# A change to a kernel

A Trainium2 kernel in raw Bass. Each change is traced through the code before it is run; then its result is given, and at the end why.

## The inputs

From the reference program:

~~~python
kernel_name = 'mk_decoder_preln_d2_seqx_r8_8f3ab1'
~~~

The reference program's inputs, by name, type and shape:

~~~text
x: float32 [32, 128, 128]
ctx_1024: float32 [32, 77, 128]
L0_attn_W_attn: float32 [128, 384]
L0_attn_b_attn: float32 [384]
L0_attn_W_proj: float32 [128, 128]
L0_attn_b_proj: float32 [128]
L0_xattn_ln1_w: float32 [128]
L0_xattn_ln1_b: float32 [128]
L0_xattn_ln2_w: float32 [128]
L0_xattn_ln2_b: float32 [128]
L0_xattn_Wq: float32 [128, 1024]
L0_xattn_Wkv: float32 [128, 2048]
L0_xattn_Wo: float32 [1024, 128]
L0_ffn_w_gate: float32 [384, 128]
L0_ffn_w_up: float32 [384, 128]
L0_ffn_w_down: float32 [128, 384]
L1_attn_w_qkv: float32 [384, 128]
L1_attn_w_out: float32 [128, 128]
L1_attn_b_out: float32 [128]
L1_xattn_Wq: float32 [128, 128]
L1_xattn_bq: float32 [128]
L1_xattn_Wkv: float32 [128, 256]
L1_xattn_bkv: float32 [256]
L1_xattn_Wproj: float32 [128, 128]
L1_xattn_bproj: float32 [128]
L1_ffn_gate_w: float32 [64, 128]
L1_ffn_gate_bias: float32 [64]
L1_ffn_eg_w: float32 [64, 64, 128]
L1_ffn_eu_w: float32 [64, 64, 128]
L1_ffn_ed_w: float32 [64, 128, 64]
L1_ffn_sg_w: float32 [128, 128]
L1_ffn_su_w: float32 [128, 128]
L1_ffn_sd_w: float32 [128, 128]
~~~

## The kernel

This version passes the check below. Parts that the changes do not touch are left out, as marked.

~~~python
from contextlib import ExitStack
import concourse.bass as bass
import numpy as np
from concourse import mybir
F32 = mybir.dt.float32
BF16 = mybir.dt.bfloat16
F32R = mybir.dt.float32r
I16 = mybir.dt.int16
I32 = mybir.dt.int32
U16 = mybir.dt.uint16
ALU = mybir.AluOpType
ACT = mybir.ActivationFunctionType
AX = mybir.AxisListType
B, T, C, L = 32, 128, 128, 77
H, D = 16, 8
HC, NC = 4, 4
XH, XD = 16, 64
XC = XH // 2
EPS = 1e-5
MASKED = -1e30
class Names:
    pass
def wait(engine, semaphore, value):
    if isinstance(semaphore, Count):
        semaphore, value = semaphore.semaphore, value + semaphore.before
    if not isinstance(value, int) or value > 0:
        engine.wait_ge(semaphore, value)
def exists(b):
    return not isinstance(b, int) or 0 <= b < B
def tok(t, b):
    if isinstance(b, int):
        return t[:, b * 128:(b + 1) * 128]
    return t[:, bass.ds(b * 128, 128)]
def one(t, b, p=128):
    if isinstance(b, int):
        return t[0:p, b:b + 1]
    return t[0:p, bass.ds(b, 1)]
class Attention:
    def __init__(self, keys, cross, paired, first_value, split_weights, measures_context, causal, mask, wq, wk, wv, wo, bq, bk, bv, base):
        self.keys, self.cross, self.first_value, self.split_weights = keys, cross, first_value, split_weights
        self.paired, self.ahead = paired, 8 if paired else 6
        self.measures_context, self.causal, self.mask = measures_context, causal, mask
        self.columns = keys + keys % 2
        self.wq, self.wk, self.wv, self.wo = wq, wk, wv, wo
        self.bq, self.bk, self.bv, self.base = bq, bk, bv, base
# ... lines 46 to 51 stand in the diff
        return self.q_pack[:, b % SLOTS, c, :]
    def keys_of_heads(self, b, c):
        if self.paired:
            return self.k_diag[:, b // 2 % RING, :, c, self.columns * (b % 2):self.columns * (b % 2 + 1)]
# ... lines 56 to 61 stand in the diff
        return self.q_pack[DATA:128, b % SLOTS, :, :]
    def wait_loaded(self, engine, b):
        if self.paired:
            wait(engine, self.s.loaded[b // 2 % SLOTS], 80 * (b // 2 // SLOTS) + 80)
        else:
            wait(engine, self.s.loaded[b % SLOTS], 80 * (b // SLOTS) + 80)
class Count:
    def __init__(self, semaphore, before):
        self.semaphore, self.before = semaphore, before
class AttentionSemaphores:
    NAMES = ("normed", "based", "transposed", "inputs_t", "keyed", "queries", "keys", "query_lows", "key_lows",
             "packed", "valued", "values", "widened", "scores", "maxed", "max_t", "max_s",
             "scores_t", "exped", "selected", "weighted", "sums_s", "sums_t", "recips", "heads_out", "heads_t", "heads_s",
             "projected_out", "updated", "measured", "loaded0", "loaded1", "loaded2", "loaded3")
    def __init__(self, sem, stage):
        def count(name, total):
            return Count(sem[name], stage * total)
        self.normed = count("normed", B)
        self.based = count("based", B)
        self.transposed = count("transposed", B)
        self.inputs_t = count("inputs_t", B)
        self.keyed = count("keyed", B)
        self.queries = count("queries", B)
        self.keys = count("keys", B)
        self.query_lows = count("query_lows", B)
        self.key_lows = count("key_lows", B)
        self.packed = count("packed", 48 * B)
        self.loaded = [Count(sem[f"loaded{k}"], (0, 20 * B, 30 * B)[stage]) for k in range(SLOTS)]
        self.valued = count("valued", B)
        self.values = count("values", B)
        self.widened = count("widened", B)
        self.scores = count("scores", NC * B)
        self.maxed = count("maxed", NC * B)
        self.max_t = count("max_t", B)
        self.max_s = count("max_s", B)
        self.scores_t = count("scores_t", NC * B)
        self.exped = count("exped", NC * B)
        self.selected = Count(sem["selected"], (0, NC * B, 2 * NC * B)[stage])
        self.weighted = count("weighted", NC * B)
        self.sums_s = count("sums_s", B)
        self.sums_t = count("sums_t", B)
        self.recips = count("recips", B)
        self.heads_out = count("heads_out", B)
        self.heads_t = count("heads_t", B)
        self.heads_s = count("heads_s", B)
        self.projected_out = count("projected_out", B)
        self.updated = count("updated", B)
# ... lines 109 to 114 stand in the diff
ROWS = 32
FED = PARTS * PART
DATA = HC * FED
SUM = D
def place(a, b):
    if not isinstance(b, int) or 0 <= b < B:
        return a, b
    if b >= B and a.later is not None:
        return a.later, b - B
    if b < 0 and a.earlier is not None:
        return a.earlier, b + B
    return None
def over_sequences(body):
    for b in range(B):
        body(b, b % SLOTS)
def two(t, q):
    if isinstance(q, int):
        return t[:, q * 128:q * 128 + 256]
    return t[:, bass.ds(q * 128, 256)]
def save_rows(engine, m, a, places, v):
    for src, rows, part in places:
        view = src[:] if src in (m.q_lo, m.k_lo) else src[:].bitcast(F32)
        engine.dma_start(rows[v, :, PART * part:PART * part + PART].rearrange("j r c t -> (r c) j t"),
                         view[:, 0:rows.shape[-1]]).then_inc(a.s.packed.semaphore, 16)
def load_rows(engine, a, b):
    s, u, v = a.s, b % SLOTS, b // 2 % 2
    wait(engine, s.packed, 96 * (b // 2) + 96)
    wait(engine, s.scores_t, NC * (b - SLOTS) + NC)
    at = 128 * (b % 2)
    engine.dma_start(a.q_pack[0:DATA, u, :, :].bitcast(F32),
                     a.q_rows[v].rearrange("j r c t -> (j r) c t")[:, :, at:at + 128]).then_inc(s.loaded[u].semaphore, 16)
    for j in range(HC):
        engine.dma_start(a.k_diag[FED * j:FED * j + FED, u, j, :, :].bitcast(F32),
                         a.k_rows[v, j, :, :, at:at + a.columns]).then_inc(s.loaded[u].semaphore, 16)
def attention_tensor(pe, nc, m, a, tail=None, in_gap=None):
    def transpose_inputs(a, q, v, maxima_before):
        s = a.s
        wait(pe, s.normed, q + 2)
        wait(pe, s.values, q)
        wait(pe, s.max_s, maxima_before)
        for k in range(2):
            last = nc.tensor.transpose(m.front[:, 128 * k:128 * k + 128], m.xn[:, k, :], m.ident[:])
        if a.cross:
            wait(pe, s.keys, q)
# ... lines 159 to 162 left out
    def ask(a, q):
        wait(pe, a.s.inputs_t, q + 2)
        wait(pe, a.s.keys, q)
        nc.tensor.matmul(m.asked[:, 0:256], a.wq, m.xt[:], start=True, stop=True)
    def key(a, q):
        n = 2 * a.columns
        nc.tensor.matmul(m.asked[:, 256:256 + n], a.wk, m.ct[:, 0:n] if a.cross else m.xt[:], start=True, stop=True)\
            .then_inc(a.s.keyed.semaphore, 2)
    def value(a, q, maxima_before):
        wait(pe, a.s.values, q)
        wait(pe, a.s.max_s, maxima_before)
        kv_t = m.ct if a.cross else m.xt
        if a.first_value:
            for k in range(2):
                nc.tensor.matmul(m.front[:, 128 + k:129 + k], a.wv, m.xt[:, 128 * k:128 * k + 1],
                                 start=True, stop=True)
        for k in range(2):
            last = nc.tensor.matmul(m.front[0:a.keys, 256 + 128 * k:384 + 128 * k],
                                    kv_t[:, a.columns * k:a.columns * k + a.keys], a.wv, start=True, stop=True)
        last.then_inc(a.s.valued.semaphore, 2)
    def scores(a, b, u, c):
        s, j = a.s, NC * b + c
        if c == 0:
            a.wait_loaded(pe, b)
        wait(pe, s.maxed, j - 1)
        bank = m.score[c % 2][:, 0:HC * a.columns]
        if a.mask is not None:
            nc.tensor.matmul(bank, m.ident_b[:], a.mask(c), start=True, stop=False)
        nc.tensor.matmul(bank.rearrange("p (h k) -> p h k", h=HC), a.queries(b, c)[0:DATA], a.keys_of_heads(b, c)[0:DATA],
                         start=a.mask is None, stop=True)\
            .then_inc(s.scores.semaphore, 1)
    def transpose_maxima(a, b, values_before):
        wait(pe, a.s.maxed, NC * b + NC)
        wait(pe, a.s.values, values_before)
        nc.tensor.matmul(m.front[DATA:128, 0:128], m.nmx[:, b % 2].rearrange("p h k c -> p (h k c)").bitcast(F32), m.ident[:],
                         start=True, stop=True)\
            .then_inc(a.s.max_t.semaphore, 1)
    def scores_t(a, b, u, c):
        s, j = a.s, NC * b + c
        if c == 0:
            wait(pe, s.max_s, b + 1)
        wait(pe, s.exped, j - 1)
        bank = m.flip[c % 2]
        for h in range(HC):
            last = nc.tensor.matmul(bank[0:a.keys, 128 * h:128 * h + 128], a.keys_of_head(b, c, h),
                                    a.queries(b, c), start=True, stop=True)
        last.then_inc(s.scores_t.semaphore, 1)
    def weigh(a, b, u, c):
        s, j = a.s, NC * b + c
        wait(pe, s.selected if a.causal else s.exped, j + 1)
        if c == 0:
            wait(pe, s.sums_s, b)
# ... lines 215 to 221 stand in the diff
        wait(pe, a.s.sums_s, b + 1)
        wait(pe, a.s.updated, b)
        for c in range(NC):
            last = nc.tensor.transpose(m.back[:, 128 * c:128 * c + 128], m.ys[:, 128 * c:128 * c + 128], m.ident[:])
        last.then_inc(a.s.sums_t.semaphore, 1)
    def transpose_heads(a, b):
        wait(pe, a.s.heads_out, b + 1)
        nc.tensor.transpose(m.back[:, 0:128], m.o[:], m.ident[:]).then_inc(a.s.heads_t.semaphore, 1)
    def project_out(a, b):
        wait(pe, a.s.heads_s, b + 1)
        nc.tensor.matmul(m.back[:, 128:256], m.ot[:], a.wo, start=True, stop=True).then_inc(a.s.projected_out.semaphore, 1)
    def body(b, u):
# ... lines 234 to 245 stand in the diff
                scores_t(*place(a, b + 1), (u + 1) % SLOTS, 0)
            if c < NC - 1 and place(a, b + 2):
                scores(*place(a, b + 2), (u + 2) % SLOTS, c + 1)
            elif c == NC - 1 and place(a, b + 3):
                scores(*place(a, b + 3), (u + 3) % SLOTS, 0)
            if c == 0 and u % 2 == 0 and front:
                transpose_inputs(*front, (u + a.ahead) // 2 % 2, maxima_before)
            if c == 0 and u % 2 == 1 and front:
                value(*front, maxima_before)
            if c == 1 and before:
                transpose_sums(*before)
            if c == 2 and before:
                transpose_heads(*before)
            if c == 2 and u % 2 == 0 and front:
                ask(*front)
            if c == 3 and u % 2 == 0 and front:
                key(*front)
            if c == 3 and before:
                project_out(*before)
            if c == 3 and place(a, b + 2):
                owner, n = place(a, b + 2)
                done = b - u % 2 + a.ahead + 2 * (u % 2)
                transpose_maxima(owner, n, min(done, B) if isinstance(b, int) and a.later is None else done if owner is a else done - B)
            if tail is not None and isinstance(b, int):
                tail(b, c)
    def front(q, v, maxima_before):
        transpose_inputs(a, q, v, maxima_before)
        ask(a, q)
        key(a, q)
        value(a, q, maxima_before)
    def opening(n):
        if n in (3, 5):
            transpose_inputs(a, n - 3, (n - 3) // 2, 0)
        if n in (4, 6):
            ask(a, n - 4)
            key(a, n - 4)
            value(a, n - 4, 0)
    def run():
        front(4, 0, 0)
        for b in range(2):
            for c in range(NC):
                scores(a, b, b, c)
            wait(pe, a.s.max_s, b)
            transpose_maxima(a, b, 6)
        front(6, 1, 2)
        scores(a, 2, 2, 0)
        scores_t(a, 0, 0, 0)
        over_sequences(body)
    if a.earlier is None and a.paired:
        return opening, run
    def keep_busy(n):
        for _ in range(n):
            nc.tensor.matmul(m.mixed[:, 0:128], m.ident[:], m.ident[:], start=True, stop=True)
    if a.earlier is None:
        pe.wait_ge(m.s.weights, m.weights_in)
        keep_busy(16)
        front(0, 0, 0)
        front(2, 1, 0)
        front(4, 0, 0)
        pe.wait_ge(m.s.masks, m.masks_in)
        for b in range(2):
            for c in range(NC):
                scores(a, b, b, c)
            wait(pe, a.s.max_s, b)
            transpose_maxima(a, b, 6)
        scores(a, 2, 2, 0)
        pe.wait_ge(m.s.zeros, 4)
        pe.wait_ge(m.s.sloped, 16 * SLOTS + 16)
# ... lines 314 to 321 stand in the diff
        if in_gap is not None:
            in_gap(1)
        transpose_heads(a, B - 1)
        if in_gap is not None:
            in_gap(2)
        project_out(a, B - 1)
def attention_scalar(act, nc, m, a, fill_last=None, rest_roots=None, tail=None, in_gap=None):
    def copy_inputs(a, q):
        wait(act, a.s.transposed, q + 2)
        wait(act, a.s.valued, q)
        if a.cross:
            nc.scalar.copy(m.ct[:, 0:2 * a.columns].rearrange("p (k t) -> p k t", k=2),
                           m.asked[:, 0:256].rearrange("p (k t) -> p k t", k=2)[:, :, 0:a.columns])
        nc.scalar.copy(m.xt[:], m.front[:, 0:256]).then_inc(a.s.inputs_t.semaphore, 2)
    def query(a, q, high):
        if high:
            nc.scalar.activation(m.q_hi[:], m.asked[:, 0:256], ACT.Identity, bias=a.bq, scale=float(D) ** -0.5)\
                .then_inc(a.s.queries.semaphore, 2)
        else:
            wait(act, a.s.keyed, q + 2)
            wait(act, a.s.packed, 48 * q)
            nc.scalar.activation(m.q_lo[:], m.asked[:, 0:256], ACT.Identity, bias=a.bq, scale=float(D) ** -0.5)
    def key(a, q, high):
        n = 2 * a.columns
        if high:
            nc.scalar.activation(m.k_hi[:, 0:n], m.asked[:, 256:256 + n], ACT.Identity, bias=a.bk, scale=1.0)\
                .then_inc(a.s.keys.semaphore, 2)
        else:
            nc.scalar.activation(m.k_lo[:, 0:n], m.asked[:, 256:256 + n], ACT.Identity, bias=a.bk, scale=1.0)
    def save_key_highs(a, q):
        wait(act, a.s.keys, q + 2)
        save_rows(act, m, a, ((m.k_hi, a.k_rows, 0), (m.k_hi, a.k_rows, 1)), q // 2 % 2)
    def copy_maxima(a, b):
        wait(act, a.s.max_t, b + 1)
        nc.scalar.copy(a.maxima(b), m.front[DATA:128, 0:128].unsqueeze(1).broadcast_to([128 - DATA, NC, T]))\
            .then_inc(a.s.max_s.semaphore, 1)
# ... lines 358 to 365 stand in the diff
        wait(act, a.s.sums_t, b)
        nc.scalar.copy(m.ys[:], m.mixed[:]).then_inc(a.s.sums_s.semaphore, 1)
    def copy_heads(a, b):
        wait(act, a.s.heads_t, b + 1)
        wait(act, a.s.projected_out, b)
        extra = one(m.v0, b) if a.first_value else a.bv
        nc.scalar.activation(m.ot[:], m.back[:, 0:128], ACT.Identity, bias=extra, scale=1.0).then_inc(a.s.heads_s.semaphore, 1)
    def body(b, u):
        before, front = place(a, b - 1), place(a, b - u % 2 + a.ahead)
        for c in range(NC):
            exponentials(a, b, c)
            if c == 0 and place(a, b + 1) and not (b == 0 and a.earlier is None):
                copy_maxima(*place(a, b + 1))
            if c == 0 and before:
                copy_sums(*before)
            if c == 1 and u % 2 == 0 and front:
                copy_inputs(*front)
            if c == 0 and u % 2 == 1 and front:
                query(*front, high=False)
            if c == 1 and u % 2 == 1 and front:
                query(*front, high=True)
                key(*front, high=False)
            if c == 2 and u % 2 == 1 and front:
                key(*front, high=True)
                if not a.paired:
                    save_key_highs(*front)
            if c == 3 and before:
                copy_heads(*before)
            if tail is not None and isinstance(b, int):
                tail(b, c)
    def front(q):
        for high in (False, True):
            query(a, q, high)
        for high in (False, True):
            key(a, q, high)
    def opening():
        root_scalar(act, nc, m, m.s, 7, at=EARLY)
        copy_inputs(a, 0)
        front(0)
        copy_inputs(a, 2)
        front(2)
        copy_inputs(a, 4)
# ... lines 408 to 439 left out
def attention_vector(dve, nc, m, a, link, rest_statistics=None, rest_variances=None, rest_norms=None, tail=None, in_gap=None):
# ... lines 441 to 446 left out
    def values(a, q):
# ... lines 448 to 451 left out
        nc.vector.tensor_copy(two(a.v_store, q)[0:a.keys], m.front[0:a.keys, 256:512]).then_inc(a.s.values.semaphore, 2)
    def maxima(a, b, c):
# ... lines 454 to 457 left out
        nc.vector.tensor_reduce(m.nmx[:, b % 2, :, 0, c],
                                m.score[c % 2][:, 0:HC * a.columns].rearrange("p (h k) -> p h k", h=HC)[:, :, 0:a.keys],
# ... lines 460 to 479 left out
    def context_statistics(b):
        dve.wait_ge(m.s.ctx_in, 16 * SLOTS)
# ... lines 482 to 484 left out
    def body(b, u):
        for c in range(NC):
# ... lines 487 to 489 left out
            if c == 1 and a.measures_context and exists(b - SLOTS):
                context_statistics(b - SLOTS)
            if c == 3 and a.measures_context and isinstance(b, int) and b >= B - SLOTS:
# ... lines 493 to 543 left out
        values(a, 0)
        normalise(a, 4)
        values(a, 2)
        rest_statistics()
        values(a, 4)
        normalise(a, 6)
        for c in range(NC):
            maxima(a, 0, c)
        rest_variances()
        for c in range(NC):
            maxima(a, 1, c)
        rest_norms()
        maxima(a, 2, 0)
    over_sequences(body)
    if a.later is None:
        update(a, B - 2)
        statistics(a, B - 2)
        if in_gap is not None:
            in_gap()
        heads_out(a, B - 1)
        update(a, B - 1)
        statistics(a, B - 1)
        wait(dve, a.s.measured, B)
def attention_pool(pool, nc, m, a, fill_later=None, tail=None):
    def add_base(a, q):
        wait(pool, a.s.normed, q + 2)
        pair = two(m.x, q).rearrange("p (k c) -> p k c", k=2)
        nc.gpsimd.tensor_tensor(pair, pair, a.base.unsqueeze(1).broadcast_to([128, 2, C]), ALU.add)\
            .then_inc(a.s.based.semaphore, 2)
    def query_lows(a, q):
        wait(pool, a.s.queries, q + 2)
        nc.gpsimd.tensor_tensor(m.q_lo[:], m.q_lo[:], m.q_hi[:].bitcast(F32), ALU.subtract)\
            .then_inc(a.s.query_lows.semaphore, 2)
    def key_lows(a, q):
        wait(pool, a.s.keys, q + 2)
        n = 2 * a.columns
        nc.gpsimd.tensor_tensor(m.k_lo[:, 0:n], m.k_lo[:, 0:n], m.k_hi[:, 0:n].bitcast(F32), ALU.subtract)\
            .then_inc(a.s.key_lows.semaphore, 2)
    def widen_values(a, b, u):
        wait(pool, a.s.values, b + 1)
        wait(pool, a.s.weighted, NC * (b - 1))
        nc.gpsimd.tensor_copy(m.vx[0:a.keys, u % 2, :, 0:D],
# ... lines 586 to 592 stand in the diff
        if a.causal:
            select(b, 0)
        if place(a, b + 1):
            widen_values(*place(a, b + 1), u + 1)
        if a.causal:
            select(b, 1)
        if tail is not None:
            tail(b)
        if u % 2 == 1 and place(a, b - 1 + a.ahead):
            query_lows(*place(a, b - 1 + a.ahead))
        if a.causal:
            select(b, 2)
        if u % 2 == 1 and place(a, b - 1 + a.ahead):
            key_lows(*place(a, b - 1 + a.ahead))
        if a.causal:
            select(b, 3)
        if u % 2 == 1 and place(a, b + 1 + a.ahead):
            add_base(*place(a, b + 1 + a.ahead))
        if a.split_weights:
            split_experts(pool, nc, m, m.es, b, u % 2)
        if fill_later is not None:
            fill_later(b)
    if a.earlier is None:
        for q in range(0, a.ahead, 2):
            add_base(a, q)
            query_lows(a, q)
            key_lows(a, q)
        widen_values(a, 0, 0)
        add_base(a, a.ahead)
    over_sequences(body)
def attention_sync(sp, m, a, load_context=None, load_experts=None, load_more=None, load_slopes=None):
    def save_queries(a, q):
        v = q // 2 % 2
        wait(sp, a.s.query_lows, q + 2)
        if a.paired and q >= SLOTS:
            a.wait_loaded(sp, q - SLOTS)
        elif q == SLOTS:
            a.wait_loaded(sp, 0)
            a.wait_loaded(sp, 1)
        save_rows(sp, m, a, ((m.q_hi, a.q_rows, 0), (m.q_lo, a.q_rows, 1), (m.q_hi, a.q_rows, 2)), v)
    def save_keys(a, q):
        wait(sp, a.s.key_lows, q + 2)
# ... lines 635 to 642 left out
    def load_pair(a, p):
# ... lines 644 to 646 left out
        sp.dma_start(a.q_pack[0:DATA, p % RING, :, :, :].rearrange("r c k t -> r (c k t)").bitcast(F32),
                     a.q_rows[p % 2].rearrange("j r c t -> (j r) (c t)")).then_inc(s.loaded[p % SLOTS].semaphore, 16)
        for j in range(HC):
            sp.dma_start(a.k_diag[FED * j:FED * j + FED, p % RING, j, :, :].bitcast(F32), a.k_rows[p % 2, j])\
                .then_inc(s.loaded[p % SLOTS].semaphore, 16)
# ... lines 652 to 662 left out
    def by_sequences(b):
        if place(a, b + SLOTS):
            load_rows(sp, *place(a, b + SLOTS))
        if b % 2 == 1 and place(a, b - 1 + a.ahead):
            save_rest(*place(a, b - 1 + a.ahead))
    def by_pairs(b):
        if b % 2 == 1 and place(a, b + a.ahead + 1) and place(a, b + a.ahead + 1)[0].cross:
# ... lines 670 to 676 left out
    def save_highs_first(q):
# ... lines 678 to 680 left out
        wait(sp, a.s.keys, q + 2)
# ... lines 682 to 686 left out
    if a.earlier is None and a.paired:
# ... lines 688 to 690 left out
        save_queries(a, SLOTS)
        save_keys(a, SLOTS)
        load_pair(a, 2)
    elif a.earlier is None:
# ... lines 695 to 700 left out
        save_queries(a, SLOTS)
        save_keys(a, SLOTS)
# ... lines 703 to 710 left out
class WideSemaphores:
    def __init__(self, sem, stage):
# ... lines 713 to 725 left out
        self.probs = sem(f"{stage}_probs")
        self.probs_t = sem(f"{stage}_probs_t")
        self.probs_s = sem(f"{stage}_probs_s")
        self.weighted = sem(f"{stage}_weighted")
# ... lines 730 to 751 left out
def wide_tensor(pe, nc, m, s, first):
# ... lines 753 to 788 left out
    def transpose_probs(p, v, n):
        j, k = STEPS * p + n, n % 2
        pe.wait_ge(s.probs, j + 1)
        wait(pe, s.prob_lows, j - 1)
        for part in range(2):
            for h in range(2):
                at = 256 * part + 128 * h
                last = nc.tensor.transpose(m.flip[k][:, at:at + 128],
                                           m.pw[:, k, h, 128 * part:128 * part + 128], m.ident[:])
        last.then_inc(s.probs_t, 1)
    def weigh(p, v, n):
        j, c, k = STEPS * p + n, n // 2, n % 2
        if n == 0:
            pe.wait_ge(s.contexts, 2 * p + 2)
        if k == 0:
            wait(pe, s.head_lows, XC * p + c - 1)
        pe.wait_ge(s.prob_lows, j + 1)
        for part in range(2):
            keys = slice(256 * part, 256 * part + 256)
            last = in_parts(m.mix[c % 2][:, 256 * k:256 * k + 256], m.kv_hi[:, v, k, part, :], m.kv_lo[:, v, k, part, :],
                            m.pwt_hi[:, k, keys], m.pwt_lo[:, k, keys], part == 0, part == 1)
        last.then_inc(s.weighted, 1)
# ... lines 811 to 826 left out
    def body(p, v):
        for n in range(STEPS):
# ... lines 829 to 832 left out
            if pair_exists(after(p, v, n - 1)[0]):
                weigh(*after(p, v, n - 1))
# ... lines 835 to 852 left out
    def tail(b, c):
        if (b, c) == (27, 1):
            pe.wait_ge(m.s.products_in, m.product_loads)
            wait(pe, first.keys, B)
# ... lines 857 to 873 left out
    def run():
# ... lines 875 to 877 left out
        weigh(PAIRS - 1, 1, STEPS - 1)
# ... lines 879 to 881 left out
def wide_scalar(act, nc, m, s):
# ... lines 883 to 887 left out
    def exponentials(p, v, n):
        j, k = STEPS * p + n, n % 2
        act.wait_ge(s.maxed, j + 1)
        wait(act, s.probs, j - 1)
# ... lines 892 to 896 left out
    def copy_probs(p, v, n):
        j, k = STEPS * p + n, n % 2
        act.wait_ge(s.probs_t, j + 1)
        wait(act, s.weighted, j - 1)
        nc.scalar.copy(m.pwt_hi[:, k, :], m.flip[k][:]).then_inc(s.probs_s, 1)
    def copy_heads(p, v, c):
        act.wait_ge(s.weighted, STEPS * p + 2 * c + 2)
# ... lines 904 to 948 left out
def wide_vector(dve, nc, m, s, first, link):
# ... lines 950 to 972 left out
    def reciprocals(p, v, n):
        j, k = STEPS * p + n, n % 2
        dve.wait_ge(s.exped, j + 1)
        wait(dve, s.probs, j - 1)
        nc.vector.reciprocal(m.rw[:, k, :], m.sums[:, k, 0:2]).then_inc(s.summed, 1)
    def prob_lows(p, v, n):
        j, k = STEPS * p + n, n % 2
        dve.wait_ge(s.probs_s, j + 1)
        nc.vector.tensor_tensor(m.pwt_lo[:, k, :], m.flip[k][:], m.pwt_hi[:, k, :].bitcast(F32),
# ... lines 982 to 1092 left out
def wide_pool(pool, nc, m, s, first):
    def probabilities(p, v, n):
# ... lines 1095 to 1097 left out
        nc.gpsimd.tensor_tensor(m.pw[:, k, :, 0:KW], m.ew[:, k, :, :],
                                m.rw[:, k, :].unsqueeze(2).broadcast_to([128, 2, KW]), ALU.mult)\
            .then_inc(s.probs, 1)
# ... lines 1101 to 1103 left out
    def inputs(p, v, step):
# ... lines 1105 to 1108 left out
        elif step == 1:
            pool.wait_ge(s.scaled, 2 * p + 2)
            wait(pool, s.weighted, STEPS * (p - 1))
# ... lines 1112 to 1144 left out
    def run():
# ... lines 1146 to 1148 left out
        wait(pool, first.weighted, NC * B)
# ... lines 1150 to 1447 left out
def moe_tensor(pe, nc, m, s):
# ... lines 1449 to 1496 left out
    def body(g, u):
        before, after = group_exists(g - 1), group_exists(g + 1)
        for k in range(NT):
# ... lines 1500 to 1504 left out
            elif before:
                project_down(g - 1, k - LAG + NT)
            if k == 5 and before:
# ... lines 1508 to 1548 left out
def moe_scalar(act, nc, m, s):
# ... lines 1550 to 1574 left out
    def body(g, u):
        before, after = group_exists(g - 1), group_exists(g + 1)
        for k in range(NT):
            if k == LAG and before:
# ... lines 1579 to 1582 left out
            elif before:
# ... lines 1584 to 1610 left out
def moe_vector(dve, nc, m, s, cross, link):
# ... lines 1612 to 1706 left out
    def body(g, u):
        before, after = group_exists(g - 1), group_exists(g + 1)
        for k in range(NT):
# ... lines 1710 to 1712 left out
            elif before:
# ... lines 1714 to 1716 left out
            if k == 6 and before:
# ... lines 1718 to 1728 left out
    def tail(b, c):
        if 0 <= NC * (b - 23) + c < NORM_STEPS:
            wait(dve, cross.measured, 8)
            norm_alone(nc, m, link, m.stats, m.rstd, m.shift, 128, EARLY, NC * (b - 23) + c)
        if (b, c) == (26, 2):
            wait(dve, cross.packed, 48 * B)
# ... lines 1735 to 1773 left out
def moe_sync(sp, m, s, cross, out, x_view):
# ... lines 1775 to 1779 left out
    def load_share(g, u, k):
        if k == 0:
            sp.wait_ge(s.rows_saved, 32 * g + 32)
        if isinstance(g, int) and g == 0 and k < SHARES:
            wait(sp, cross.scores_t, NC * (B - 4 if k < 2 else B - 2))
# ... lines 1785 to 1922 left out
def program(nc, io, out):
    arena = ExitStack()
    with arena:
# ... lines 1926 to 1928 left out
            def sb(name, shape, dtype=F32):
                return stack.enter_context(nc.sbuf_tensor(name, shape, dtype))
# ... lines 1931 to 1934 left out
        sb = placer(arena)
# ... lines 1936 to 1957 left out
        m.causal = sb("causal", [128, HC * T], BF16)
        m.xn = sb("xn", [128, 2, C])
        m.cs = sb("cs", [128, 4, C])
        m.nmax = sb("nmax", [128, 2, HC])
# ... lines 1962 to 1990 left out
        with ExitStack() as part:
# ... lines 1992 to 1995 left out
            m.k_diag0 = over("k_diag0", [128, SLOTS, HC, NC, T], F32R)
            m.q_pack0 = over("q_pack0", [128, SLOTS, NC, T], F32R)
        with ExitStack() as part:
# ... lines 1999 to 2005 left out
            m.unused_attn0 = over("unused_attn0", [128, SLOTS * NC * (HC + 1) * T - 4 * 1024 - 2 * T])
# ... lines 2007 to 2012 left out
        with ExitStack() as part:
            over = placer(part)
            m.k_diag1 = over("k_diag1", [128, RING, HC, NC, 2 * T], F32R)
# ... lines 2016 to 2023 left out
        with ExitStack() as part:
            over = placer(part)
            m.unused = over("unused", [128, 2])
        with ExitStack() as part:
            over = placer(part)
            m.unused_front = over("unused_front", [128, NC * 2 * T])
            m.share_b = over("share_b", [128, SHARES, 512])
            m.ms = over("ms", [128, GB * E])
            m.w = over("w", [128, GB * E])
            m.share_t = over("share_t", [128, 256])
            m.gs = over("gs", [128, GB * EG])
            m.ga = over("ga", [128, GB * EG])
            m.ge = over("ge", [128, GB * EG])
            m.gp = over("gp", [128, GB * EG])
            m.gq = over("gq", [128, GB * EG])
            m.g8 = over("g8", [128, GB, 8])
            m.m8 = over("m8", [128, GB, 8])
            m.na = over("na", [128, GB])
            m.tw = over("tw", [128, GB])
            m.tx = over("tx", [128, GB])
            m.ty = over("ty", [128, GB])
        with ExitStack() as part:
            over = placer(part)
            m.q_pack2 = over("q_pack2", [128, RING, NC, 2, T], F32R)
        with ExitStack() as part:
            over = placer(part)
            m.g16 = over("g16", [128, 3, FT * QW], I16)
            m.u16 = over("u16", [128, 2, FT * QW], U16)
        m.score_hi = sb("score_hi", [128, XH, C], F32R)
        m.out_hi = sb("out_hi", [128, XH, C], F32R)
        with ExitStack() as part:
            over = placer(part)
            m.raw = over("raw", [128, 2, 3, 128])
        m.wug = sb("wug", [128, 2 * FT * C])
        m.wdn = sb("wdn", [128, FI])
        m.ys = sb("ys", [128, NC * T])
        m.o = sb("o", [128, C])
        m.ot = sb("ot", [128, T])
        with ExitStack() as part:
            over = placer(part)
            m.kv = over("kv", [128, 2, 2, 2, C])
            m.kvt_hi = over("kvt_hi", [128, 2, 2, T], F32R)
            m.pw = over("pw", [128, 2, 2, 256])
# ... lines 2067 to 2073 stand in the diff
            m.ew = over("ew", [128, 2, 2, KW])
        with ExitStack() as part:
            over = placer(part)
            m.rq = over("rq", [128, 2, 512])
            m.rqt = over("rqt", [128, 2, 512])
            m.up16 = over("up16", [128, FT * B * T], I16)
            m.sig = over("sig", [128, 2, FT * QW])
            m.wug_t = over("wug_t", [128, 2 * FT * C])
            m.wdn_t = over("wdn_t", [128, FI])
        with ExitStack() as part:
            over = placer(part)
            m.xg = over("xg", [128, GB, C])
            m.xf = over("xf", [128, 512])
            m.x_hi0 = over("x_hi0", [128, 512], F32R)
            m.x_hi1 = over("x_hi1", [128, 512], F32R)
            m.x_lo1 = over("x_lo1", [128, 512], F32R)
            m.sl = over("sl", [128, 2, 512])
            m.h = over("h", [128, 2, 512])
            m.h_hi = over("h_hi", [128, 3, 512], F32R)
            m.h_lo = over("h_lo", [128, 3, 512], F32R)
            m.sa = over("sa", [128, GB * E])
            m.se = over("se", [128, GB * E])
            m.sp = over("sp", [128, GB * E])
            m.sq = over("sq", [128, GB * E])
            m.yt = over("yt", [128, 512])
        m.x_hi, m.x_lo = (m.x_hi0, m.x_hi1), (m.x_lo0, m.x_lo1)
        m.q_hi = sb("q_hi", [128, 2 * T], F32R)
        m.q_lo = sb("q_lo", [128, 2 * T])
        m.k_hi = sb("k_hi", [128, 2 * T], F32R)
        m.k_lo = sb("k_lo", [128, 2 * T])
# ... lines 2104 to 2110 stand in the diff
            over = placer(part)
            m.v_store0 = over("v_store0", [128, B * C])
            m.unused_alibi = over("unused_alibi", [128, H * T], BF16)
            m.alibi = over("alibi", [128, H * T], BF16)
        with ExitStack() as part:
            over = placer(part)
            m.unused_values = over("unused_values", [128, B * C + H * T // 2])
            m.out_lo = over("out_lo", [128, XH, C], F32R)
            m.ca = over("ca", [128, 2, C])
        m.k_diag2 = sb("k_diag2", [128, RING, HC, NC, 2 * (L + L % 2)], F32R)
        m.bank = bank = [arena.enter_context(nc.psum_tensor(f"bank{i}", [128, 512], F32)) for i in range(8)]
        m.score, m.flip, m.front = bank[0:2], bank[2:4], bank[6]
        m.mix, m.ask, m.out, m.products = bank[4:6], bank[6], bank[7], bank[7]
        m.mixed, m.back, m.asked = bank[4], bank[5], bank[7]
        m.gate_bank, m.up_bank, m.h1, m.out_bank, m.misc = bank[0:2], bank[2:4], bank[4:6], bank[6], bank[7]
        m.s, m.es = Names(), Names()
        m.s.loaded = [sem(f"all_loaded{k}") for k in range(x_parts)]
        m.s.patterns = sem("all_patterns")
        m.s.weights = sem("all_weights")
        m.s.masks = sem("all_masks")
        m.s.scaled = sem("all_scaled")
        m.s.filled = sem("all_filled")
        m.s.sloped = sem("all_sloped")
        m.s.products_in = sem("all_products_in")
        m.s.affine_in = sem("all_affine_in")
        m.s.wide_in = sem("all_wide_in")
        m.s.ctx_in = sem("all_ctx_in")
        m.s.stats = sem("all_stats")
        m.s.quantised = sem("all_quantised")
        m.s.to_root = sem("all_to_root")
        m.s.rooted = sem("all_rooted")
        m.s.chain = sem("all_chain")
        m.s.zeros = sem("all_zeros")
        m.s.route = sem("all_route")
        m.s.stored = sem("all_stored")
        m.es.split_hi, m.es.split = sem("experts_split_hi"), sem("experts_split")
        m.es.raw = [sem("experts_raw0"), sem("experts_raw1")]
        shared = {n: sem(f"attention_{n}") for n in AttentionSemaphores.NAMES}
        s0, s3, s4 = (AttentionSemaphores(shared, n) for n in range(3))
        s1, s2, s5 = WideSemaphores(sem, "wide"), FeedForwardSemaphores(sem, "ffn"), ExpertSemaphores(sem, "moe")
        m.fs = s2
        s4.copied = [sem("cross_copied0"), sem("cross_copied1")]
        col = lambda k: m.cols[:, k:k + 1]
        attn0 = Attention(
            keys=T, cross=False, paired=False, first_value=False, split_weights=False, measures_context=True,
            causal=True, mask=lambda c: m.alibi[:, 512 * c:512 * c + 512],
            wq=m.w0[:, 0:128], wk=m.w0[:, 128:256], wv=m.w0[:, 256:384], wo=m.w0o[:],
            bq=col(0), bk=col(1), bv=col(2), base=m.bases[:, 0, :])
        attn1 = Attention(
            keys=T, cross=False, paired=True, first_value=True, split_weights=False, measures_context=False,
            causal=True, mask=lambda c: m.causal[:],
            wq=m.w3[:, 0:128], wk=m.w3[:, 128:256], wv=m.w3[:, 256:384], wo=m.w3o[:],
            bq=col(6), bk=col(6), bv=None, base=m.bases[:, 1, :])
        cross = Attention(
            keys=L, cross=True, paired=True, first_value=False, split_weights=True, measures_context=False, causal=False, mask=None,
            wq=m.w4q[:], wk=m.w4kv[:, 0:128], wv=m.w4kv[:, 128:256], wo=m.w4o[:],
# ... lines 2167 to 2172 stand in the diff
            a.q_rows, a.k_rows = (nc.dram_tensor(f"{side}_rows{n}", (2, HC, FED, NC, 2 * columns), F32, kind="Internal").ap()
                                  for side, columns in (("q", T), ("k", a.columns)))
        alibi_rows = nc.dram_tensor("alibi_slopes", (128 - DATA, H * T), F32, kind="Internal").ap()
        m.share_rows = nc.dram_tensor("share_rows", (2, E, 512), F32, kind="Internal").ap()
        def row(name, p=128):
            return io[name].rearrange("(a c) -> a c", a=1).broadcast_to([p, io[name].shape[0]])
        tiles = lambda a: a.rearrange("(n p) c -> p n c", p=128)
        first_loads = [
            (m.w0[:], io["attn0_wqkv"]), (m.w0o[:], io["L0_attn_W_proj"]), (m.ident[:], io["identity"]),
            (m.ident_b[:], io["identity_b"]), (m.cols[:, 0:6], io["bias_columns"]), (m.bases[:, 0, :], row("L0_attn_b_proj"))]
        m.weights_in = 16 * len(first_loads)
        mask_loads = [(m.alibi[:], io["alibi"])]
        m.masks_in = 16 * len(mask_loads)
        product_loads = [(m.wide_w[:, 4 * g:4 * g + 4, :, :], io["wide_w"][:, 4 * g:4 * g + 4]) for g in range(4)]
        m.product_loads = 16 * len(product_loads)
        affine_loads = [
            (m.affine[:, 0, :], row("L0_xattn_ln2_w")), (m.affine[:, 1, :], row("L0_xattn_ln2_b")),
            (m.affine[:, 2, :], row("L0_xattn_ln1_w")), (m.affine[:, 3, :], row("L0_xattn_ln1_b"))]
        later_loads = [
            (m.wug[:, 0:FI].rearrange("p (n c) -> p n c", c=C), tiles(io["L0_ffn_w_up"])),
            (m.wug[:, FI:2 * FI].rearrange("p (n c) -> p n c", c=C), tiles(io["L0_ffn_w_gate"])),
            (m.wdn[:], io["L0_ffn_w_down"]), (m.causal[:], io["causal"]), (m.w3[:], io["attn1_wqkv_t"]),
            (m.w3o[:], io["attn1_wout_t"]), (m.bases[:, 1, :], row("L1_attn_b_out")),
            (m.w4q[:], io["cross_wq"]), (m.w4kv[:], io["cross_wkv"]), (m.w4o[:], io["L1_xattn_Wproj"]),
            (m.bases[:, 2, :], row("L1_xattn_bproj")), (m.gate_w[:], io["moe_gate_t"]),
            (m.gate_b[:], row("L1_ffn_gate_bias")), (m.fresh_e[:], io["fresh_experts"]),
            (m.fresh_g[:], io["fresh_groups"])]
        m.wide_loads = 16 * len(later_loads)
        with nc.Block() as block:
            @block.sync
            def _(sp):
                x_view = m.x[:].rearrange("t (b c) -> t b c", c=C)
                ctx_view = m.ctx[0:L, :].rearrange("t (b c) -> t b c", c=C)
                def load_x(k):
                    sp.dma_start(x_view[:, k * per:(k + 1) * per, :],
                                 io["x"][k * per:(k + 1) * per].rearrange("b t c -> t b c"))\
                        .then_inc(m.s.loaded[k], 16)
                def load_more(b):
                    if b < SLOTS:
                        sp.dma_start(ctx_view[:, b * per:(b + 1) * per, :],
                                     io["ctx_1024"][b * per:(b + 1) * per].rearrange("b t c -> t b c"))\
                            .then_inc(m.s.ctx_in, 16)
# ... lines 2215 to 2237 left out
                def load_slopes():
                    sp.wait_ge(m.s.filled, 2)
                    for u in range(SLOTS):
# ... lines 2241 to 2250 left out
                attention_sync(sp, m, cross, load_context, load_experts)
# ... lines 2252 to 2255 left out
            def _(pool):
# ... lines 2257 to 2265 left out
                def clear_values(before):
                    nc.gpsimd.memset(m.vx[:], 0.0).then_inc(m.s.zeros, 1)
                    pool.wait_ge(m.s.zeros, before + 1)
                    nc.gpsimd.memset(m.vx[:, :, :, SUM:SUM + 1], 1.0).then_inc(m.s.zeros, 1)
# ... lines 2270 to 2286 left out
                attention_pool(pool, nc, m, cross, tail=tail)
# ... lines 2288 to 2290 left out
            def _(act):
# ... lines 2292 to 2316 left out
                attention_scalar(act, nc, m, cross, tail=tail, in_gap=gap)
                run_experts()
            @block.vector
            def _(dve):
# ... lines 2321 to 2354 left out
                attention_vector(dve, nc, m, cross, link, tail=tail)
                run_experts()
            @block.tensor
            def _(pe):
# ... lines 2359 to 2366 left out
                attention_tensor(pe, nc, m, cross, tail, gap)
                run_experts()
def constants():
# ... lines 2370 to 2375 left out
    causal = np.repeat(hidden[:, None, :], HC, 1)
    alibi = at[None, :] * slope[:, None]
    alibi = np.where(future[:, None, :], np.float32(MASKED), alibi[None])
    blocks = np.zeros((128, RING, HC, NC), np.float32)
    alibi_rows = np.zeros((HC, 2, NC, HC, NC, T), np.float32)
    for j in range(HC):
        for c in range(NC):
            blocks[DATA + j * 2 * NC + c, :, j, c] = 1.0
            alibi_rows[j, 0, c, j, c] = 1.0
            alibi_rows[j, 1, c, j, c] = at * slope[c * HC + j]
# ... lines 2386 to 2391 left out
def layouts(w):
    place = np.arange(C)
    order = 32 * (place // HC % NC) + D * (place % HC) + place // (NC * HC)
# ... lines 2395 to 2432 left out
~~~

## The check

Each version is built for the chip and then run in the instruction-level simulator with its race detector on. The run must end, and the outputs must be finite and agree with the reference within bounds. A version can fail by a data race, a semaphore race, a deadlock, NaN or inf, wrong values, a read of memory that it has not written, or a refusal by the build. The simulator fills memory that was never written with NaN and refuses most reads of bytes that still belong to an earlier tile.

## Change 1, to the kernel above

~~~diff
--- before.py
+++ after.py
@@ -46,6 +46,7 @@
         self.k_diag = self.q_pack = self.v_store = None
         self.q_rows = self.k_rows = self.ones = None
         self.s = self.earlier = self.later = None
+        self.quarters_before = 0
     def queries(self, b, c):
         if self.paired:
             return self.q_pack[:, b // 2 % RING, c, b % 2, :]
@@ -56,6 +57,8 @@
         return self.k_diag[:, b % SLOTS, :, c, :]
     def keys_of_head(self, b, c, h):
         return self.keys_of_heads(b, c)[:, h, 0:self.keys]
+    def quarter(self, b, c):
+        return (self.quarters_before + NC * b + c) % QUARTERS
     def maxima(self, b):
         if self.paired:
             return self.q_pack[DATA:128, b // 2 % RING, :, b % 2, :]
@@ -109,6 +112,7 @@
         self.measured = count("measured", B)
 SLOTS = 4
 RING = 3
+QUARTERS = 5
 FIRST, SECOND = slice(0, B // 2), slice(B // 2, B)
 EARLY, REST = slice(0, 8), slice(8, B)
 PARTS, PART = 3, 8
@@ -215,7 +219,7 @@
             wait(pe, s.widened, b + 1)
         for h in range(HC):
             last = nc.tensor.matmul(m.mixed[ROWS * h:ROWS * h + ROWS, 128 * c:128 * c + 128],
-                                    m.vx[0:a.keys, u % 2, HC * c + h, :], m.pt[0:a.keys, c, h, :],
+                                    m.vx[0:a.keys, u % 2, HC * c + h, :], m.pt[0:a.keys, a.quarter(b, c), h, :],
                                     start=True, stop=True)
         last.then_inc(s.weighted.semaphore, 1)
     def transpose_sums(a, b):
@@ -234,12 +238,9 @@
         before, front = place(a, b - 1), place(a, b - u % 2 + a.ahead)
         maxima_before = b + 2 - (B if front and front[0] is not a else 0)
         for c in range(NC):
-            if c == 2:
-                weigh(a, b, u, 0)
-                weigh(a, b, u, 1)
             if c == 0 and before:
-                weigh(*before, (u - 1) % SLOTS, 2)
-                weigh(*before, (u - 1) % SLOTS, 3)
+                for quarter in range(NC):
+                    weigh(*before, (u - 1) % SLOTS, quarter)
             if c < NC - 1:
                 scores_t(a, b, u, c + 1)
             elif place(a, b + 1):
@@ -314,8 +315,8 @@
         scores_t(a, 0, 0, 0)
     over_sequences(body)
     if a.later is None:
-        weigh(a, B - 1, SLOTS - 1, 2)
-        weigh(a, B - 1, SLOTS - 1, 3)
+        for quarter in range(NC):
+            weigh(a, B - 1, SLOTS - 1, quarter)
         if in_gap is not None:
             in_gap(0)
         transpose_sums(a, B - 1)
@@ -358,8 +359,8 @@
     def exponentials(a, b, c):
         s, j = a.s, NC * b + c
         wait(act, s.scores_t, j + 1)
-        wait(act, s.weighted, j - NC + 1)
-        nc.scalar.activation(m.pt[0:a.keys, c, :, :].rearrange("p h t -> p (h t)"), m.flip[c % 2][0:a.keys, :],
+        wait(act, s.weighted, j - QUARTERS + 1)
+        nc.scalar.activation(m.pt[0:a.keys, a.quarter(b, c), :, :].rearrange("p h t -> p (h t)"), m.flip[c % 2][0:a.keys, :],
                              ACT.Exp).then_inc(s.exped.semaphore, 1)
     def copy_sums(a, b):
         wait(act, a.s.weighted, NC * b + NC)
@@ -586,7 +587,7 @@
                               tok(a.v_store, b)[0:a.keys].rearrange("p (h d) -> p h d", d=D)).then_inc(a.s.widened.semaphore, 1)
     def select(b, c):
         wait(pool, a.s.exped, NC * b + c + 1)
-        probs = m.pt[:, c, :, :]
+        probs = m.pt[:, a.quarter(b, c), :, :]
         nc.gpsimd.affine_select(probs, probs, [[0, HC], [1, T]], ALU.is_ge, 0.0, base=0, channel_multiplier=-1)\
             .then_inc(a.s.selected.semaphore, 1)
     def body(b, u):
@@ -2067,7 +2068,7 @@
             m.pwt_hi = over("pwt_hi", [128, 2, 512], F32R)
             m.pwt_lo = over("pwt_lo", [128, 2, 512], F32R)
             m.rw = over("rw", [128, 2, 2])
-            m.unused_pads = over("unused_pads", [128, 72])
+            m.unused_pads = over("unused_pads", [128, 72 + (QUARTERS - NC) * HC * T])
             m.kvt = over("kvt", [128, 2, 2, 256])
             m.kvt_lo = over("kvt_lo", [128, 2, 2, T], F32R)
             m.qs = over("qs", [128, 2, 2, 2, T])
@@ -2104,7 +2105,7 @@
         m.xt = sb("xt", [128, 2 * T])
         m.ct = sb("ct", [128, 2 * T])
         m.vx = sb("vx", [128, 2, H, ROWS])
-        m.pt = sb("pt", [128, NC, HC, T])
+        m.pt = sb("pt", [128, QUARTERS, HC, T])
         m.nmx = sb("nmx", [128, 2, HC, 2, NC], F32R)
         m.rs = sb("rs", [128, H])
         with ExitStack() as part:
@@ -2167,6 +2168,7 @@
             bq=col(3), bk=col(4), bv=col(5), base=m.bases[:, 2, :])
         attn0.s, attn1.s, cross.s = s0, s3, s4
         attn1.later, cross.earlier = cross, attn1
+        cross.quarters_before = NC * B
         stages = (attn0, m.k_diag0, m.q_pack0, m.v_store0), (attn1, m.k_diag1, m.q_pack1, m.v_store1), \
                  (cross, m.k_diag2, m.q_pack2, m.v_store2)
         for n, (a, a.k_diag, a.q_pack, a.v_store) in enumerate(stages):
~~~

### Trace

1. Hunks in order.
 - `quarters_before = 0`, `quarter(b, c)` and `QUARTERS = 5`: a running ring index for `m.pt`.
 - `weigh`: the moving operand becomes `m.pt[0:a.keys, a.quarter(b, c), h, :]`.
 - PE `body`: the two `weigh` calls at c == 2 go, and all four of the previous sequence run at c == 0. The closing code issues four.
 - `exponentials`: the wait becomes `j - QUARTERS + 1`, and the write goes to the ring quarter. `select` uses the same quarter.
 - `unused_pads` grows by 512 words and `pt` by 512 words per partition.
 - `cross.quarters_before = NC * B`.

2. Does the ring wait match the ring? Exponential j overwrites quarter j-5, whose `weigh` makes `weighted` j-4. The wait is j-5+1 = j-4. For j = 0..4 in attn0 the value is not positive and the quarters are unused. At b = 15, c = 1, j = 61, slot 1, previous user 56, wait 57. At b = 31, c = 3, j = 127, slot 2, previous user 122, wait 123. The ring closes.

3. Stage edges. Cross j = 0 has quarter 128 % 5 = 3; attn1 j = 123 also has 3, and the local wait -4 plus `before` is 124 into attn1. attn1 restarts at quarter 0 after attn0, but `copy_sums(31)` made ACT wait for `weighted` 128. Both edges hold. `place` supplies the owner, so attn1's sequence 31, weighed in cross body 0, uses attn1's index.

4. Can the moved `weigh` deadlock? At body b, c = 0, PE needs `exped` or `selected` up to 4b.
 - exp(b-1, 3) needs `scores_t` 4b, issued in body b-1 at c = 2, and `weighted` 4b-5. Body b-1 has already given 4b-4.
 - exp(b, 0) needs `weighted` 4b-4, present. exp(b, 1) needs 4b-3, given before `scores_t(b, 1)` on PE.
 - `copy_sums(b-1)` needs `weighted` 4b, issued at c = 0 before any later ACT dependence.
 - Pool `widen_values(b+1)` needs 4b; the selections up to 4b come from its previous body.
 In attn0 the first trip has no predecessor, and the last four calls run after the loop. No cycle appears.

5. Bank 4, `m.mixed`. `weigh(b-1, 0)` waits for `sums_s` b-1, hence for the ACT read of sequence b-2. `copy_sums(b-1)` waits for all four quarters. The Trainium skill's PSUM page makes a PE write together with an ACT read in one bank an error; these waits separate them. The `widened` wait moves along with `weigh`, and the `vx` reuse wait 4(b-1) still covers b-2.

6. Operands: `pt` stays fp32 SBUF with the same rows. The select works on all 128 partitions only for causal stages, where keys = 128. Legal as before.

7. Layout. Take word 0 as the start of `q_hi`, since the preceding parts close their stacks and so share these addresses. q and k 0..1024, `xt` and `ct` to 1536, `vx` to 2560. `pt` ended at 4608 and now ends at 5120; `nmx` ends at 5184, `rs` at 5200. The wide part: `pwt_lo` ends at 4608, `rw` padded to 4616, pads 584, so `kvt` begins at 5200. Before, 4616 + 72 = 4688 matched too. The wide alignment is restored.

8. Is the expert part realigned? It has no pad. With GB = 4 (512 columns a group): `xg` 512, `xf` 1024, `x_hi0` 1536, `x_hi1` 2048, `x_lo1` 2560, `sl` 3584, `h` 4608, `h_hi` 6144, `h_lo` 7680, then `sa`, `se`, `sp`, `sq`. `sa` starts at 7680 in both versions.

9. `k_diag2` has three slots of 4·4·156 = 2496 words. Before: slot 0 at 4688..7184, slot 1 at 7184..9680. After: slot 0 at 5200..7696, slot 1 from 7696. So `sa` lay wholly after slot 0, 496 words into slot 1. Now its words 7680..7696 are the last 16 words of slot 0: head row 3, quarter 3, the odd sequence's end columns.

10. Does that matter? Pairs run 0..15 with slot p % 3. Pair 13 (b = 26, 27) is slot 1, pair 14 slot 2, pair 15 (b = 30, 31) slot 0. Slot 1 is free once `scores_t` reaches 112, by body 28. Slot 0 is read by `scores(31, 3)` at body 29, c = 2, and by `scores_t(31, 3)` at body 31, c = 2. An `sa` write in bodies 28 to 30 was safe and now is not.

11. When is `sa` written? Those lines are left out. The printed evidence is indirect: the DVE `tail` normalises the early rows from b = 23 and waits for `cross.packed` at (26, 2). `load_share` for g = 0, after `rows_saved`, splits its waits between `NC * (B - 4)` and `NC * (B - 2)`. Such a split pays only if group 0 is routed before cross ends. If routing began only in the gap, after the last `scores_t`, the overlap would be harmless.

12. Other overlays. `h_hi` slot 0 now lies on `pt` quarter 4; its value depends on PE products issued after the last `weigh`. `h` already lay on `pt`. The end of `k_diag2` moves from 12176 to 12688 words; the SBUF total cannot be formed.

13. Weighing: the ring, its waits and the wide alignment hold. The exposed place is the expert part, where `sa` meets live keys of pair 15 with no wait chosen for slot 0. A tail-time write there is unordered with the PE reads, and the race detector should meet it before wrong values appear. A data race is the forecast, tempered by the unseen write site.

Verdict before the run: it fails with a data race (chance of passing: 42 in 100).

### Result

The version read memory that it had not written, or went out of bounds.

~~~text
RuntimeError: Attempt to read data for sbuf tensor k_diag2 (id: 155) accessed memory that's potentially conflicting with
  - sa (line 1931, 
~~~

## Trying a fix

Steps 9 and 10 found it: `sa`, at word 7680, enters slot 0 of `k_diag2`, now 5200..7696. The cut message names that pair. The expert part needs the 512-word shift; a pad before `h_hi` covers quarter 4 of `pt` and realigns everything behind.

~~~diff
--- before.py
+++ after.py
@@ -2091,4 +2091,5 @@
             m.sl = over("sl", [128, 2, 512])
             m.h = over("h", [128, 2, 512])
+            m.unused_quarters = over("unused_quarters", [128, (QUARTERS - NC) * HC * T])
             m.h_hi = over("h_hi", [128, 3, 512], F32R)
             m.h_lo = over("h_lo", [128, 3, 512], F32R)
~~~

`h_hi` starts at 5120 and `sa` at 8192, again 496 words into slot 1 of `k_diag2`, while `xg` to `h` keep their places over `q_hi` to `pt`. The run reached cross, so the earlier stages held. The risk is left-out waits near the end that relied on the old order of `weigh`. It seems small beside the restored alignment. Chance of passing: 83 in 100.

The patched version passed the check.

The run confirms that realigning the tail of the expert part satisfies the check; the patched version was not run on a chip. The patch cures the overlap on slot 0 and keeps the whole change, for 512 more words of overlay. The forecast's "so the earlier stages held" went too far: reaching cross showed no refusal before it, not right values.

## Why change 1 failed

The deciding rule comes from the task's check: the simulator refuses most reads of bytes that still belong to an earlier tile. Before the change, placement protected the keys of pair 15. Slot 0 of `k_diag2` ended at word 7184 and `sa` began 496 words later, inside slot 1, whose pair 13 is finished earlier.

A chip could be harmed too: the bytes are shared and live, so PE could multiply with routing values in head row 3, quarter 3 (not run).

The trace in hindsight. Steps 8 to 10 reached the real overlap with the right numbers, which rest on `GB` = 4. The cut message names the two tiles but no slot; that slot 0 is the one read follows from those numbers and fits the pass after the realignment. Step 13 went wrong in naming the kind of failure: "the race detector should meet it before wrong values appear". It weighed a race against wrong values and never tried the ownership check. The check's text says that the simulator "refuses most reads of bytes that still belong to an earlier tile". `sa` and `k_diag2` are two tiles over the same bytes, so a PE read after the `sa` write is refused whether or not a wait orders the two.

Step 11 inferred early routing from the waits in `load_share`. The message supports that `sa` is written while `k_diag2` is still read, but does not prove the inference from those waits. Step 13's claim that the write is "unordered with the PE reads" is not shown either: the lines that write `sa`, with their waits, are left out. Step 12's remark on `h_hi` over `pt` quarter 4 rested on a dependence that it did not quote. The patched version moves `h_hi` off that quarter, so its pass does not settle that point. Steps 2 to 5, on the ring, the waits and bank 4, stand.

To carry over. When a buffer grows below hand-aligned overlays, recompute every part that shares the addresses, not only the one padded, down to which ring slot each tile meets. Where a live tile is then overlaid by another, consider the simulator's ownership refusal as well as a race.
